# A change to a kernel

A Trainium2 kernel in raw Bass. Each change is traced through the code before it is run; then its result is given, and at the end why.

## The inputs

From the reference program:

~~~python
kernel_name = 'mk_decoder_postln_d1_seqx_r8_5a9664'
~~~

The reference program's inputs, by name, type and shape:

~~~text
x: float32 [64, 64, 128]
ctx_1024: float32 [64, 64, 128]
L0_attn_mask: bool [4, 256]
L0_attn_W_qk: float32 [128, 1024]
L0_attn_W_v: float32 [128, 128]
L0_attn_W_out: float32 [128, 128]
L0_attn_b_out: float32 [128]
L0_attn_conv: float32 [8, 21]
L0_xattn_w_igate: float32 [4, 384]
L0_xattn_b_igate: float32 [4]
L0_xattn_w_fgate: float32 [4, 384]
L0_xattn_b_fgate: float32 [4]
L0_xattn_ln_weight: float32 [128]
L0_ffn_shared_up: float32 [1, 128, 512]
L0_ffn_shared_down: float32 [1, 512, 128]
L0_ffn_routed_up: float32 [8, 128, 512]
L0_ffn_routed_down: float32 [8, 512, 128]
L0_ffn_router_w: float32 [128, 8]
~~~

## The kernel

This version passes the check below. Parts that the changes do not touch are left out, as marked.

~~~python
import concourse.bass as bass
from concourse import mybir
from contextlib import ExitStack
F32 = mybir.dt.float32
F32R = mybir.dt.float32r
BF16 = mybir.dt.bfloat16
I32 = mybir.dt.int32
ALU = mybir.AluOpType
ACT = mybir.ActivationFunctionType
AX = mybir.AxisListType
P = 128
B, S, D = 64, 64, 128
NT = B * S // P
GT = 4
NG = NT // GT
W = GT * P
H, DQ = 8, 64
DV = D // H
MAXPOS = 10
NH, DH = 4, 32
FF, E = 512, 8
# ... lines 22 to 31 stand in the diff
ROW = D + 2
GATE, DEST = D, D + 1
DUMP = 9
REG = B * S + P
NR = NG // 2
# ... lines 37 to 43 stand in the diff
    def __call__(self, ins):
        self.n += 1
        ins.then_inc(self.sem, 1)
        self.eng.wait_ge(self.sem, self.base + self.n)
    def start(self, base):
        self.base, self.n = base, 0
def pause(eng, sem, value, passed):
    eng.wait_ge(sem, value)
    eng.sem_inc(passed, 1)
def spread(ap, shape):
    return ap.unsqueeze(len(shape) - 1).broadcast_to(shape)
def decoder_layer(nc, x, ctx_in, w_qk, w_v, w_out, b_out, conv, w_ig, b_ig, w_fg, b_fg, ln_w,
                  sh_up, sh_down, ro_up, ro_down, router_w, out):
    es = ExitStack()
    def sb(name, shape, dt=F32):
        return es.enter_context(nc.sbuf_tensor(name, shape, dt))
    def sem(name):
        return es.enter_context(nc.semaphore(name))
    pair = es.enter_context(nc.psum_tensor("pair", [P, 2, 512], F32))
    bank = [pair[:, n, :] for n in range(2)]
# ... lines 64 to 66 left out
    out_tok = out.rearrange("(t a) s d -> (a s) t d", a=2)
    conv_pad = nc.dram_tensor("conv_pad", (H, P), F32, kind="Internal").ap()
    slots = nc.dram_tensor("slots", (E * REG + FILL_TILES * P, ROW), F32, kind="Internal").ap()
    routed = nc.dram_tensor("routed", (2 * B * S + DUMP * P, D), F32, kind="Internal").ap()
    tkr = sb("tkr", [P, NT, ROW])
    tok = tkr[:, :, 0:D]
    x2T = sb("x2T", [P, NT * P])
    total_in = sb("total_in", [P, NT, D])
    wup = sb("wup", [P, E * FF])
# ... lines 76 to 78 left out
    ident = sb("ident", [P, P])
# ... lines 80 to 94 left out
    HR = P // GT
# ... lines 96 to 105 left out
    prob = sb("prob", [P, GT, H * S])
# ... lines 107 to 111 left out
    vblk = sb("vblk", [P, GT * 8, 2, DV + 1])
# ... lines 113 to 116 left out
    stats = sb("stats", [P, GT, 6])
# ... lines 118 to 156 left out
    mvf = sb("mvf", [P, NT, 2])
# ... lines 158 to 164 left out
    hotb = sb("hotb", [P, RT, E], BF16)
    psum_e = sb("psum_e", [P, RT])
    p2nd = sb("p2nd", [P, RT])
# ... lines 168 to 191 stand in the diff
    toffi = sb("toffi", [1, ENTRIES], I32)
    prefill = x2T[:, 0:DUMP * ROW].rearrange("p (b r) -> p b r", r=ROW)
    shT = [qblk[a][:, :, :, :].rearrange("p n h s -> p (n h s)").rearrange("p (c w) -> p c w", w=W) for a in range(2)]
    NX = 2 * NP
    xr = [zbuf[:, n * ROW:(n + 1) * ROW] for n in range(NX)]
    yr = [rh[0][:, :, :, :].rearrange("p a h s -> p (a h s)")[:, n * D:(n + 1) * D] for n in range(4)]
    xrT = cT[0][:, 0:2 * P].rearrange("p (a d) -> p a d", a=2)
    wst = [a[:, :, :].rearrange("p a b -> p (a b)") for a in (decay, cmat)]
    wst_hi, wst_lo = ([w[:, 4 * q:4 * q + 4, :].rearrange("p a b -> p (a b)") for q in range(2)] for w in (wq_hi, wq_lo))
# ... lines 201 to 209 stand in the diff
    res_ok stat_ok mv_ok lnv_ok rstd_ok x1_ok asteps cs_ok x1T_ps x1T_ok cT_ps cT_ok g_ps
    vc_ps nrm_ok nsq_ok fabs_ok fexp_ok flog_ok igsteps rh_ok mrow_ok emx_ok floor_ok qblk_ok
    vals_ok vald_ok dd_ps decay_ok c_ok u_ps h_ok hsq_ok hva_ok hn_ok hln_ok hrs_ok res1_ok mv1_ok
# ... lines 213 to 234 stand in the diff
        return bank[5 if r < NR - 2 else 6][:, 264:264 + (RT + 1) * E]
    def up_bank(q, b):
        return bank[2 + 2 * q + b]
# ... lines 238 to 243 left out
    def _(sp):
# ... lines 245 to 261 left out
        sp.dma_start(conv_pad, cpad[:, :]).then_inc(s["stored"], 16)
        sp.wait_ge(s["stored"], 16)
        sp.dma_start(hankel, bass.AP(tensor=conv_pad.tensor, offset=0, ap=[[1, S], [P, H], [1, S]])).then_inc(s["ld_hank"], 16)
# ... lines 265 to 267 left out
        for n in range(FILL_TILES // DUMP):
            rows = slice(E * REG + n * DUMP * P, E * REG + (n + 1) * DUMP * P)
            if n > 0:
                sp.wait_ge(s["pr_ps"], 2 * n)
            sp.dma_start(slots[rows, :].rearrange("(b p) r -> p b r", p=P), prefill[:, :, :]).then_inc(s["st_out"], 16)
# ... lines 273 to 284 left out
        def second_copy(g):
# ... lines 286 to 289 left out
            sp.dma_start(tk1[:, r, 0:D], tok[:, r, :]).then_inc(s["tk_ok"], 16)
# ... lines 291 to 301 left out
        sp.dma_start(wup[:, :].rearrange("p (e f) -> p e f", e=E), ro_up.rearrange("e h f -> h e f")).then_inc(s["ld_wup"], 16)
# ... lines 303 to 308 left out
        def load_pair(p, m):
            row = sp.value_load(toffi[0:1, bass.ds(p, 1)], min_val=0, max_val=E * REG - 2 * P)
            both = zbuf[:, 2 * m * ROW:(2 * m + 2) * ROW].rearrange("p (a r) -> p a r", a=2)
            sp.dma_start(both, slots[bass.ds(row, 2 * P), :].rearrange("(a p) r -> p a r", p=P)).then_inc(ld_xr[m], 16)
        def pair_again(i, m):
            for n in (2 * m, 2 * m + 1):
                sp.wait_ge(sc_y[n % 4], 16 * (4 * i - 3 + n // 4))
            load_pair(i * NP + m, m)
# ... lines 317 to 320 left out
        def load_alone(t):
            n = t % NX
            sp.wait_ge(sc_y[n % 4], 16 * ((t - NX) // 4 + 1))
            row = sp.value_load(toffi[0:1, t - MATES:t - MATES + 1], min_val=0, max_val=E * REG + (SLOT_TILES - 1) * P)
            sp.dma_start(xr[n][:, :], slots[bass.ds(row, P), :]).then_inc(ld_xr[n // 2], 16)
        sp.wait_ge(s["toff_ok"], 1)
# ... lines 327 to 331 left out
        for e in range(E):
            row = sp.value_load(padi[0:1, e:e + 1], min_val=0, max_val=E * REG - P)
            sp.dma_start(slots[bass.ds(row, P), :], slots[E * REG + e * P:E * REG + e * P + P, :]).then_inc(s["stored"], 16)
        sp.wait_ge(s["toff_ok"], 2)
        sp.wait_ge(scat[NR - 2], 16 * 2 * RT)
# ... lines 337 to 362 stand in the diff
        st = Steps(pool, s["const_p"])
        def x_lo(g, q):
            pool.wait_ge(s["xhi_ok"], g + 1)
            if not isinstance(g, int) or g >= 2:
                pool.wait_ge(s["z_ps"], H * (g - 1))
            pool.wait_ge(s["xT_ok"], g + 1)
            pool.tensor_tensor(xT_lo[q][:, :], xTp[q][:, :], xT_hi[q][:, :], ALU.subtract).then_inc(s["xlo_ok"], 1)
# ... lines 370 to 376 left out
        st(pool.affine_select(out=ident[:, :], in_=ident[:, :], compare_op=ALU.not_equal, fill=1.0,
                              base=0, pattern=[[-1, P]], channel_multiplier=1))
        st(pool.memset(flip[:, :], 0.0))
        st(pool.affine_select(out=flip[:, :].rearrange("p (a s) -> p a s", a=2), in_=flip[:, :].rearrange("p (a s) -> p a s", a=2),
                              compare_op=ALU.not_equal, fill=1.0, base=1 - S, pattern=[[0, 2], [1, S]], channel_multiplier=1))
        st(pool.memset(trib[:, :], 1.0))
        st(pool.affine_select(out=trib[:, :], in_=trib[:, :], compare_op=ALU.is_gt, fill=0.0, base=0,
                              pattern=[[1, P]], channel_multiplier=-1))
# ... lines 385 to 393 left out
        st(pool.iota(io_full[:, :], [[2 * P, NT // 2]], base=2 * P - 1, channel_multiplier=0, allow_small_or_imprecise_dtypes=True))
        st(pool.iota(io_tau[:, :], [[1, ALONE]], base=0, channel_multiplier=0, allow_small_or_imprecise_dtypes=True))
        st(pool.iota(cum[:, 0, :], [[REG, E]], base=0, channel_multiplier=0, allow_small_or_imprecise_dtypes=True))
        st(pool.iota(tkr[:, :, :].bitcast(I32)[:, :, DEST], [[1, NT]], base=0, channel_multiplier=NT))
        bias_in(0)
        x_lo(1, 1)
        bias_in(1)
# ... lines 401 to 406 stand in the diff
            for n in range(2):
                x_lo(2 * i + n, n)
                bias_in(2 * i + n)
        mst = Steps(pool, s["mask_ok"])
        key = ident[:, :].rearrange("p (i r) -> p i r", i=GT)[:, :, HR // 2:HR]
        tiles = [P, 2 * GT, GT, HR // 2]
# ... lines 413 to 428 left out
        def weighted(g):
# ... lines 430 to 432 left out
            pool.tensor_tensor(hlw[:, :, :].rearrange("p (k h) d -> p k (h d)", k=GT),
                               hst[g % 2][:, :, :].rearrange("p (k h) d -> p k (h d)", k=GT),
                               lnw[:, :].unsqueeze(1).broadcast_to([P, GT, D]), ALU.mult).then_inc(s["hlw_ok"], 1)
        def rows_of(g):
# ... lines 437 to 440 left out
            for h in range(NH // 2, NH):
                pool.tensor_scalar(rh[g % 2][:, :, h, :], amax[:, :].rearrange("p (a s) -> p a s", a=2),
                                   row[:, NH + h:NH + h + 1], row[:, h:h + 1], ALU.mult, ALU.add).then_inc(s["rh_ok"], 1)
        def scatter(n):
# ... lines 445 to 449 left out
            pool.indirect_dma_start(slots, bass.IndirectOffsetOnAxis(ap=slot[:, k, t:t + 1], axis=0),
                                    (tkr, tk1)[k][:, t, :], None).then_inc(scat[g // 2], 16)
# ... lines 452 to 526 left out
        first = IN_B
# ... lines 528 to 559 left out
    def _(act):
# ... lines 561 to 621 left out
        def group_a(g, q, more, turn=True, first=False, front=False):
# ... lines 623 to 687 left out
        group_a(0, 0, True, first=True)
# ... lines 689 to 733 left out
        def group_b(g):
            now, before, last = 0 <= g < NG, 0 <= g - 1 < NG, 0 <= g - 2 < NG
            after, second = 0 <= g + 1 < NG, 0 <= g + 2 < NG
# ... lines 737 to 787 left out
        act.wait_ge(s["st_out"], 16 * (FILL_TILES // DUMP))
# ... lines 789 to 791 left out
        act.activation(sup_hi[:, :], sup[:, :], ACT.Copy).then_inc(s["xhi_ok"], 1)
# ... lines 793 to 819 left out
        def gelu(t, n):
            act.wait_ge(s["up_ps"], t + 1)
            act.activation(hT[:, n % 2, :], bank[2 + n % 2][:, :], ACT.Gelu).then_inc(s["hT_ok"], 1)
        def w_high(p, q):
            e = act.value_load(texpi[0:1, bass.ds(p, 1)], min_val=0, max_val=E - 1)
            if not (isinstance(p, int) and p < 2):
                act.wait_ge(s["up_ps"], 2 * p - 2)
            act.activation(wst_hi[q], wup[:, bass.ds(e * FF, FF)], ACT.Copy).then_inc(s["wq_ok"], 1)
        def rows_high(p, q):
            act.wait_ge(s["xr_ps"], 2 * p + 2)
            act.activation(xp_hi[q], bank[q][:, 0:2 * P], ACT.Copy).then_inc(s["xhi_ok"], 1)
        def gelu_pair(p, q):
            for b in range(2):
                act.wait_ge(s["up_ps"], 2 * p + b + 1)
                act.activation(prob[:, 2 * q + b, :], up_bank(q, b)[:, :], ACT.Gelu).then_inc(s["hT_ok"], 1)
        def pair_step(p, q, more=True):
            rows_high(p, q)
            gelu_pair(p - 1, 1 - q)
            if more:
                w_high(p + 1, 1 - q)
        act.wait_ge(s["ld_wup"], 16)
        act.wait_ge(s["toff_ok"], 3)
        w_high(0, 0)
        rows_high(0, 0)
# ... lines 844 to 874 stand in the diff
        def warm(n):
            for _ in range(n):
                mm(bank[4][:, 0:P], ident[:, :], ident[:, :], start=True, stop=True)
        def filler(b, n):
            for _ in range(n):
                mm(bank[b][:, 0:P], ident[:, :], ident[:, :], start=True, stop=True)
# ... lines 881 to 892 left out
        def z_mm(g, h):
# ... lines 894 to 900 left out
            mm(bank[4 + h % 2][:, :], wq_hi[:, h, :], xl[:, :], start=False, stop=True).then_inc(s["z_ps"], 1)
        def proj(g, k):
            pe.wait_ge(s["oT_ok"], GT * g + k + 1)
            mm(bank[2 + k % 2][:, 264:264 + D], oT[:, :], wo[:, :], start=True, stop=True).then_inc(s["pr_ps"], 1)
        def out_turn(g, k):
            pe.wait_ge(s["o_ok"], GT * g + k + 1)
            pe.transpose(bank[2 + k % 2][:, 136:136 + P], o[:, :], ident[:, :]).then_inc(s["oT_ps"], 1)
# ... lines 908 to 947 left out
        def group_a(g):
            more, first, last = g + 1 < NG, g == 0, g == NG - 1
# ... lines 950 to 1125 left out
        def ranks(r):
# ... lines 1127 to 1132 left out
            to = places(r)
            mm(to, one_row[:, :], cum[:, r, :].unsqueeze(1).broadcast_to([1, RT + 1, E]), start=True, stop=False,
               skip_group_check=True)
            mm(to[:, 0:RT * E], trib[:, :], hotb[:, :, :].rearrange("p t e -> p (t e)"), start=False, stop=False,
               skip_group_check=True)
# ... lines 1138 to 1151 left out
        def group_b(g):
            now, last = 0 <= g < NG, 0 <= g - 2 < NG
            after, second = 0 <= g + 1 < NG, 0 <= g + 2 < NG
# ... lines 1155 to 1192 left out
            if g == NG - 1:
                pe.wait_ge(s["c_ok"], NT - 1)
# ... lines 1195 to 1199 left out
        pe.wait_ge(s["res_ok"], NT + GT)
        for g in range(NG):
            group_b(g)
        def sh_down_mm(g):
            pe.wait_ge(s["sh_ok"], FC * g + FC)
            if g >= 2:
                pe.wait_ge(s["base_ok"], g - 1)
# ... lines 1207 to 1211 left out
        pe.wait_ge(s["c_ok"], NT)
# ... lines 1213 to 1230 left out
        def expert(t):
            return pe.value_load(texpi[0:1, bass.ds(t, 1)], min_val=0, max_val=E - 1)
        def loads(t):
            m = t % NX // 2
            return len(range(m, MATES, NP)) + len([u for u in range(2 * MATES, min(t + 2, SLOT_TILES)) if u % NX // 2 == m])
        def turn(t):
            if t % 2 == 0:
                pe.wait_ge(ld_xr[t % NX // 2], 16 * loads(t))
# ... lines 1239 to 1248 stand in the diff
            m.then_inc(s["up_ps"], 1)
        def down(t, n):
            e = expert(t - MATES)
            pe.wait_ge(s["hT_ok"], t + 1)
            if not (isinstance(t, int) and t < 2):
                pe.wait_ge(s["y_ok"], t - 1)
# ... lines 1255 to 1258 left out
        def turn_pair(p, m, i):
            pe.wait_ge(ld_xr[m], 16 * (i + 1))
            for a in range(2):
                if a == 0 and not (isinstance(p, int) and p < 2):
                    pe.wait_ge(s["xrT_ok"], 2 * p - 2)
                pe.transpose(bank[m % 2][:, a * P:(a + 1) * P], xr[2 * m + a][:, 0:D], ident[:, :]).then_inc(s["xr_ps"], 1)
        def up_pair(p, q):
            pe.wait_ge(s["wst_ok"], 2 * p + 2)
            pe.wait_ge(s["xrT_ok"], 2 * p + 2)
            for c in range(FC):
                b, k = c // 2, slice(c * P, (c + 1) * P)
                if c % 2 == 0 and not (isinstance(p, int) and p < 2):
                    pe.wait_ge(s["hT_ok"], 2 * p - 3 + b)
# ... lines 1272 to 1275 left out
                if c % 2 == 1:
                    m.then_inc(s["up_ps"], 1)
        def down_pair(p, q):
            e = expert(p)
            pe.wait_ge(s["hT_ok"], 2 * p + 2)
            for a in range(2):
                if not (isinstance(p, int) and p == 0):
                    pe.wait_ge(s["y_ok"], 2 * p + a - 1)
                for c in range(FC):
                    m = mm(bank[6 + a][:, 0:D], hTp[:, q, c // 2, c % 2, a, :],
                           wdn[:, bass.ds(e * (FC * D) + c * D, D)], start=(c == 0), stop=(c == FC - 1))
                m.then_inc(s["y_ps"], 1)
        def pair_step(p, m, i):
            if not (isinstance(p, int) and p < 2):
                turn_pair(p, m, i)
            if not (isinstance(p, int) and p < 1):
                up_pair(p - 1, (m - 1) % 2)
# ... lines 1293 to 1310 stand in the diff
        pe.wait_ge(s["sh_ok"], FC * (NG - 1) + 2)
        turn_pair(0, 0, 0)
        turn_pair(1, 1, 0)
        sh_down_mm(NG - 1)
        pe.wait_ge(s["ld_wdn"], 16)
        for p in range(NP):
            pair_step(p, p, 0)
        pe.wait_ge(s["toff_ok"], 3)
# ... lines 1319 to 1325 stand in the diff
        up_pair(MATES - 1, (MATES - 1) % 2)
        down_pair(MATES - 2, (MATES - 2) % 2)
        turn(first + 1)
        up(first, first)
        down_pair(MATES - 1, (MATES - 1) % 2)
        for t in range(first + 2, SLOT_TILES):
            turn(t)
            up(t - 1, t - 1)
            down(t - 2, t - 2)
# ... lines 1335 to 1343 stand in the diff
        tt, tsc, stt = dve.tensor_tensor, dve.tensor_scalar, dve.scalar_tensor_tensor
        dve.sem_inc(s["res_ok"], GT)
        dve.sem_inc(s["pT_ok"], 1)
        st = Steps(dve, s["vsteps"])
        dve.wait_ge(s["ld_conv"], 16)
        lo = S - 1 - MAXPOS
        nn = 2 * MAXPOS + 1
        dve.tensor_copy(cpad[:, lo:lo + nn], cin[:, :]).then_inc(s["cpad_ok"], 1)
        dve.tensor_copy(cpad[:, 0:lo], cin[:, 0:1].broadcast_to([H, lo])).then_inc(s["cpad_ok"], 1)
        dve.tensor_copy(cpad[:, lo + nn:P], cin[:, nn - 1:nn].broadcast_to([H, P - lo - nn])).then_inc(s["cpad_ok"], 1)
# ... lines 1354 to 1360 left out
        tt(xT_lo[0][:, :], bank[7][:, :], xT_hi[0][:, :], ALU.subtract).then_inc(s["xlo_ok"], 1)
        for w in range(2):
            for e in range(2):
                dve.wait_ge(s["wq_ok"], 2 * w + e + 1)
                stt(wq_cut[1][:, w, :, e, :], wqk_cut[:, w, :, e, :], DQ ** -0.5 if w == 0 else 1.0, wq_cut[0][:, w, :, e, :],
                    ALU.mult, ALU.subtract).then_inc(s["wqlo_ok"], 1)
# ... lines 1367 to 1391 left out
        def layernorm(g, mv_sem, rstd_sem, src, dst, done):
            dve.wait_ge(rstd_sem, g + 1)
            for k in range(GT):
                tsc(dst[:, k, :], src[:, k, :], mv[:, k, 0:1], rstd[:, k:k + 1],
                    ALU.subtract, ALU.mult).then_inc(done, 1)
# ... lines 1397 to 1448 left out
                dve.tensor_copy(al[0][r, k, :, :].rearrange("p a s -> p (a s)"), arow[r, :]).then_inc(s["keys_ok"], 1)
        def group_a(g, first=False, last=False):
# ... lines 1451 to 1474 left out
        group_a(0, first=True)
# ... lines 1476 to 1507 left out
        def variance(g):
# ... lines 1509 to 1511 left out
            stt(hva[:, :], hva[:, :], 1.0 / DH, nsq[:, :], ALU.mult, ALU.add).then_inc(s["hva_ok"], 1)
        def residual_b(g):
            dve.wait_ge(s["hrs_ok"], g + 1)
            dve.wait_ge(s["hlw_ok"], g + 1)
            tt(hlw[:, :, :], hlw[:, :, :], spread(hrs[:, :], [P, GT * NH, DH]), ALU.mult).then_inc(s["hn_ok"], 1)
            dve.wait_ge(s["hn_ok"], g + 1)
            h3 = hlw[:, :, :].rearrange("p (k h) d -> p k (h d)", k=GT)
            tt(res[:, :, :], h3, tok[:, g4(g * GT), :], ALU.add).then_inc(s["res1_ok"], 1)
            dve.wait_ge(s["res1_ok"], g + 1)
        def moments_b(g):
# ... lines 1522 to 1525 left out
            for k in range(GT):
                dve.bn_aggr(mv[:, k, :], stats[:, k, :]).then_inc(s["mv1_ok"], 1)
# ... lines 1528 to 1532 left out
        def route_logits(b):
            dve.wait_ge(s["lg_ok"], 2 * b + 2)
            r(dve.tensor_reduce(m8[:, :], lg[:, :, :], AX.X, ALU.max))
            tt(lg[:, :, :], lg[:, :, :], spread(m8[:, :], full), ALU.subtract).then_inc(s["lmax_ok"], 1)
# ... lines 1537 to 1551 left out
        def route_hot(b):
            r(tt(hot[:, 1, :, :], cand[:, :, :], spread(m8[:, :], full), ALU.is_equal))
            tt(hotb[:, :, :], hot[:, 0, :, :], hot[:, 1, :, :], ALU.add).then_inc(s["hotb_ok"], 1)
        def route_gates(b):
            c = slice(b * RT, b * RT + RT)
            r(dve.reciprocal(tkr[:, c, GATE], psum_e[:, :]))
            r(tt(tk1[:, c, GATE], p2nd[:, :], tkr[:, c, GATE], ALU.mult))
        def route_slots(b):
            dve.wait_ge(s["rank_ps"], b + 1)
            at = places(b)
            dve.tensor_copy(cum[:, b + 1, :], at[0:1, RT * E:(RT + 1) * E]).then_inc(s["cum_ok"], 1)
# ... lines 1563 to 1621 stand in the diff
            stt(total_in[:, r, :], tok[:, r, :], 2.0, bank[4 + g % 2][:, :].rearrange("p (k d) -> p k d", k=GT),
                ALU.mult, ALU.add).then_inc(s["base_ok"], 1)
        def head_sums(g):
            dve.wait_ge(s["cs_ok"], 16 * (g + 1))
            c3 = cs[g % 2][:, :, :].rearrange("p k (h d) -> p (k h) d", h=NH)
            bst(dve.tensor_reduce(vsum[:, :], c3, AX.X, ALU.add))
        def values_d(g):
            c3 = cs[g % 2][:, :, :].rearrange("p k (h d) -> p (k h) d", h=NH)
            stt(vals[g % 2][:, :, :, :].rearrange("p k h d -> p (k h) d")[:, :, 0:DH], spread(vsum[:, :], [P, GT * NH, DH]),
                -1.0 / DH, c3, ALU.mult, ALU.add).then_inc(s["vald_ok"], 1)
# ... lines 1632 to 1732 left out
        def x_out(t, n):
            dve.wait_ge(s["xr_ps"], t + 1)
            dve.tensor_copy(xrT[:, n % 2, :], bank[n % 2][:, 0:P]).then_inc(s["xrT_ok"], 1)
        def w_out(t, n):
            e = dve.value_load(texpi[0:1, bass.ds(t - MATES, 1)], min_val=0, max_val=E - 1)
            if t >= 2 * MATES + 2:
                pause(dve, s["up_ps"], t - 1, s["passed_dve"])
            dve.tensor_copy(wst[n % 2], wup[:, bass.ds(e * FF, FF)]).then_inc(s["wst_ok"], 1)
        def y_out(t, n, times):
            dve.wait_ge(s["y_ps"], t + 1)
            if not (isinstance(t, int) and t < 4):
                dve.wait_ge(sc_y[n % 4], 16 * times)
            tsc(yr[n % 4][:, :], bank[6 + n % 2][:, 0:D], xr[n % NX][:, GATE:GATE + 1], None,
                ALU.mult).then_inc(s["y_ok"], 1)
        def w_low(p, q):
            e = dve.value_load(texpi[0:1, bass.ds(p, 1)], min_val=0, max_val=E - 1)
            pause(dve, s["wq_ok"], 5 + p, s["passed_dve"])
            tt(wst_lo[q], wup[:, bass.ds(e * FF, FF)], wst_hi[q], ALU.subtract).then_inc(s["wst_ok"], 2)
        def rows_low(p, q):
            dve.wait_ge(s["xhi_ok"], 2 * NG + 2 + p)
            tt(xp_lo[q], bank[q][:, 0:2 * P], xp_hi[q], ALU.subtract).then_inc(s["xrT_ok"], 2)
        def pair_step(p, m, i):
            known = isinstance(p, int)
            rows_low(p, m % 2)
            if not known or p >= 2:
                t, n = 2 * p - 4, 2 * m - 4
                y_out(t, n, t // 4 if known else 4 * i + n // 4)
            if not known or p >= 1 and p + 1 < MATES:
                w_low(p + 1, (m + 1) % 2)
            if known and p + 1 == MATES:
                w_out(2 * MATES, 0)
            if not known or p >= 2:
                y_out(t + 1, n + 1, (t + 1) // 4 if known else 4 * i + (n + 1) // 4)
        dve.wait_ge(s["ld_wup"], 16)
        w_low(0, 0)
        rows_low(0, 0)
        w_low(1, 1)
# ... lines 1770 to 1779 stand in the diff
        w_out(first + 1, first + 1)
        y_out(first - 3, first - 3, (first - 3) // 4)
# ... lines 1782 to 1825 stand in the diff
        'L0_ffn_shared_up', 'L0_ffn_shared_down', 'L0_ffn_routed_up', 'L0_ffn_routed_down', 'L0_ffn_router_w']
def kernel(**inputs):
# ... lines 1828 to 1841 left out
~~~

## The check

Each version is built for the chip and then run in the instruction-level simulator with its race detector on. The run must end, and the outputs must be finite and agree with the reference within bounds. A version can fail by a data race, a semaphore race, a deadlock, NaN or inf, wrong values, a read of memory that it has not written, or a refusal by the build. The simulator fills memory that was never written with NaN and refuses most reads of bytes that still belong to an earlier tile.

## Change 1, to the kernel above

~~~diff
--- before.py
+++ after.py
@@ -22,10 +22,14 @@
 FC = FF // P
 FILL_TILES = 2 * NT + E
 SLOT_TILES = FILL_TILES - 1
-PAIRS = (8, 16, 25)
+PAIRS = (8, 16, 24)
 MATES = PAIRS[-1]
 ALONE = SLOT_TILES - 2 * MATES
 ENTRIES = MATES + ALONE
+EARLY = 3 * NT // 4
+EG = EARLY // GT
+FIRST_LATE = 2 * MATES + E
+BY_ACT = FIRST_LATE + 2
 NP = 8
 IN_B = 21
 IN_LOOP = IN_B + 32
@@ -37,7 +41,7 @@
 RT = 2 * GT
 BIG = 1e30
 LN_EPS = 1e-5
-N_CONST, N_TABLES, N_MASK = 16, 23, 17
+N_CONST, N_TABLES, N_MASK = 16, 26, 17
 class Steps:
     def __init__(self, eng, sem):
         self.eng, self.sem, self.base, self.n = eng, sem, 0, 0
@@ -168,24 +172,31 @@
     io_e = sb("io_e", [P, E])
     io_128 = sb("io_128", [1, NT])
     io_full = sb("io_full", [1, NT // 2])
+    io_even = sb("io_even", [1, NT // 2])
+    regs = sb("regs", [1, 2 * E])
     io_tau = sb("io_tau", [1, ALONE])
     io_reg = sb("io_reg", [1, E])
     cum = sb("cum", [1, NR + 1, E])
     one_row = sb("one_row", [1, P])
     sel = sb("sel", [P, 2, RT, E])
     slot = sb("slot", [P, 2, NT], I32)
-    one8 = sb("one8", [1, E])
+    one8 = sb("one8", [1, 2 * E])
     cnt = sb("cnt", [1, E])
     padi = sb("padi", [1, E], I32)
     gt = sb("gt", [1, E, NT])
     ntile = sb("ntile", [1, E])
-    ctile = sb("ctile", [1, E])
-    skip = sb("skip", [1, E])
-    capf = sb("capf", [1, E + 1])
+    ctile = sb("ctile", [1, 2 * E])
+    skip = sb("skip", [1, 2 * E])
+    capf = sb("capf", [1, 2 * E + 1])
     used = sb("used", [1, E + 1])
     more = sb("more", [1, E])
+    begin = sb("begin", [1, 2 * E + 1])
+    left = sb("left", [1, 2 * E])
+    step = sb("step", [1, 2 * E])
     tau0 = sb("tau0", [1, ALONE])
-    tcmp = sb("tcmp", [1, ALONE, E])
+    free = vblk[0:1, :, :, :].rearrange("p t a d -> p (t a d)")
+    tcmp = free[:, 0:ALONE * 2 * E].rearrange("p (n w) -> p n w", n=ALONE)
+    tlate = sb("tlate", [1, ALONE])
     texp = sb("texp", [1, ALONE])
     texpi = sb("texpi", [1, ENTRIES], I32)
     toff = sb("toff", [1, ALONE])
@@ -201,9 +212,10 @@
     xp_hi, xp_lo = ([w[1][:, q * 2 * P:(q + 1) * 2 * P] for q in range(2)] for w in (xT_hi, xT_lo))
     x2_hi, x2_lo = ([w[:, 4 * n:4 * n + 4, :].rearrange("p a b -> p (a b)") for n in range(2)] for w in (wq_hi, wq_lo))
     sup_hi, sup_lo = xT_hi[0], xT_lo[0]
-    hT = prob[:, 2:4, :]
+    hT = prob[:, 0:2, :]
     hTp = prob[:, :, :].rearrange("p (q b) (c a d) -> p q b c a d", q=2, c=2, a=2)
     y0, y1, fin = (a[:, :].rearrange("p (t d) -> p t d", d=D) for a in (wup, wdn, x2T))
+    y0e = tkr[:, :, :].rearrange("p t r -> p (t r)")[:, 0:EARLY * D].rearrange("p (t d) -> p t d", d=D)
     names = """ld_tok ld_tok1 ld_wqk ld_conv ld_hank bias_ok qzero_ok ld_attn ld_small ld_gw ld_wup ld_wdn ld_sh cpad_ok
     const_p const_v wq_ok read_ok prep_ps gw_ok vsteps xT_ps xT_ok xhi_ok xlo_ok
     wqlo_ok z_ps z_ok s_ps v_ps v_ok logit_ok exp_ok pT_ps pT_ok av_ps o_ok oT_ps oT_ok pr_ps
@@ -213,22 +225,25 @@
     rstd1_ok x2_ok bsteps x2T_ps lg_ps lg_ok lmax_ok lexp_ok tokb_ok lnd_ok fl_ps hlw_ok
     tk_ok x2e_ok shift_ok rsteps hotb_ok rank_ps cum_ok slot_ok cnt_ok toff_ok iota_ok
     pre_ok mask_ok shu_ps sh_ok shd_ps shk_ps base_ok xr_ps xrT_ok up_ps wst_ok hT_ok y_ps y_ok passed_pool
-    passed_dve keys_ok passed_pe mv2_ok rstd2_ok fina_ok find_ok tot_ps stored st_out""".split()
+    passed_dve keys_ok passed_pe mv2_ok rstd2_ok fina_ok find_ok tot_ps stored st_out early_ok wsa_ok""".split()
     s = {n: sem(n) for n in names}
     ld_xr = [sem(f"ld_xr{n}") for n in range(NP)]
     sc_y = [sem(f"sc_y{n}") for n in range(4)]
-    ld_y = [sem(f"ld_y{n}") for n in range(NG)]
+    ld_y = [sem(f"ld_y{n}") for n in range(EG)]
     scat = [sem(f"scat{n}") for n in range(NR)]
     al_ok = [sem(f"al_ok{k}") for k in range(GT)]
     def g4(t):
         return bass.ds(t, GT)
     SH_BANK = [0, 1, 7, 3]
-    FIN_BANK = [4, 5, 0, 1, 2, 3, 6, 7]
-    A_TILES = [(3, g + 1) for g in range(NG - 3)] + [(4, NG - 2), (0, NG - 2), (4, NG - 1)]
-    D_TILES = [(1, g + 1) for g in range(NG - 3)] + [(0, NG - 3), (4, NG - 2), (0, NG - 2)]
+    FIN_BANK = {EG: 4, EG + 1: 5}
+    A_TILES = [4, 4, 4, 4, 4, 0, 4, 2]
+    def a_done(g):
+        return len([n for n in range(g + 1) if A_TILES[n] > 0])
+    def d_done(g):
+        return len([n for n in range(g + 1) if A_TILES[n] < GT])
     def total(t):
         g, k = t // GT, t % GT
-        return bank[FIN_BANK[g]][:, k * D:(k + 1) * D]
+        return total_in[:, t, :] if g < EG else bank[FIN_BANK[g]][:, k * D:(k + 1) * D]
     def x_bank(g):
         return bank[4 if g == 0 else 0]
     def places(r):
@@ -337,26 +352,38 @@
         pair_loop(PAIRS[0] // NP, PAIRS[1] // NP)
         sp.wait_ge(s["toff_ok"], 3)
         sp.wait_ge(scat[NR - 1], 16 * 2 * RT)
+        sp.wait_ge(s["stored"], 16 * (1 + E))
         pair_loop(PAIRS[1] // NP, MATES // NP)
-        pair_again(MATES // NP, 0)
         sp.wait_ge(s["toff_ok"], 4)
-        sp.wait_ge(s["stored"], 16 * (1 + E))
         for t in range(2 * MATES, SLOT_TILES):
             load_alone(t)
+        def sums_in(g, first, second):
+            r = slice(g * GT, g * GT + GT)
+            for k, y in enumerate((first, second)):
+                sp.dma_start(y[:, r, :], routed[k * B * S:(k + 1) * B * S, :].rearrange("(p t) d -> p t d", t=NT)[:, r, :])\
+                    .then_inc(ld_y[g % EG], 16)
+        def result_out(g):
+            r = slice(g * GT, g * GT + GT)
+            if A_TILES[g] > 0:
+                sp.wait_ge(s["fina_ok"], a_done(g))
+            if A_TILES[g] < GT:
+                sp.wait_ge(s["find_ok"], d_done(g))
+            sp.dma_start(out_tok[:, r, :], fin[:, r, :]).then_inc(s["stored"], 16)
+        for n in range(4):
+            sp.wait_ge(sc_y[n], 16 * len(range(n, FIRST_LATE, 4)))
+        sp.wait_ge(s["base_ok"], NG)
+        for g in range(EG):
+            if g >= 3:
+                sp.wait_ge(ld_y[g - 3], 32)
+            sums_in(g, y0e, fin)
+        for g in range(2):
+            result_out(g)
         for n in range(4):
             sp.wait_ge(sc_y[n], 16 * len(range(n, SLOT_TILES, 4)))
-        for g in range(NG):
-            r = slice(g * GT, g * GT + GT)
-            if g >= 2:
-                sp.wait_ge(ld_y[max(g - 3, 0)], 32)
-            for k, y in enumerate((y0, y1)):
-                sp.dma_start(y[:, r, :], routed[k * B * S:(k + 1) * B * S, :].rearrange("(p t) d -> p t d", t=NT)[:, r, :])\
-                    .then_inc(ld_y[g], 16)
-        for g in range(NG):
-            r = slice(g * GT, g * GT + GT)
-            sp.wait_ge(s["fina_ok"], A_TILES[g][1])
-            sp.wait_ge(s["find_ok"], D_TILES[g][1])
-            sp.dma_start(out_tok[:, r, :], fin[:, r, :]).then_inc(s["stored"], 16)
+        for g in range(EG, NG):
+            sums_in(g, y0, y1)
+        for g in range(2, NG):
+            result_out(g)
         sp.wait_ge(s["stored"], 16 * (1 + E + NG))
     @block.gpsimd
     def _(pool):
@@ -401,6 +428,9 @@
         st(pool.memset(prefill[:, :, :], 0.0))
         pool.iota(prefill[:, :, :].bitcast(I32)[:, :, DEST], [[P, DUMP]], base=2 * B * S,
                   channel_multiplier=1).then_inc(s["pre_ok"], 1)
+        st(pool.iota(io_even[:, :], [[2 * P, NT // 2]], base=P, channel_multiplier=0, allow_small_or_imprecise_dtypes=True))
+        st(pool.memset(regs[:, :], float(REG)))
+        st(pool.memset(regs[:, E - 1:E], float((1 - E) * REG)))
         for q in range(2):
             pool.memset(qblk[q][:, :, :, :], 0.0).then_inc(s["qzero_ok"], 1)
         with pool.Fori(1, NG // 2) as i:
@@ -844,31 +874,38 @@
         w_high(1, 1)
         for p in range(1, NP):
             pair_step(p, p % 2)
-        with act.Fori(1, MATES // NP) as i:
-            for m in range(NP):
-                pair_step(NP * i + m, m % 2)
-        pair_step(MATES - 1, (MATES - 1) % 2, more=False)
+        for p in range(NP, MATES):
+            pair_step(p, p % 2, more=p + 1 < MATES)
         gelu_pair(MATES - 1, (MATES - 1) % 2)
+        def w_copy(t, n):
+            e = act.value_load(texpi[0:1, t - MATES:t - MATES + 1], min_val=0, max_val=E - 1)
+            act.wait_ge(s["up_ps"], t - 1)
+            act.activation(wst[n % 2], wup[:, bass.ds(e * FF, FF)], ACT.Copy).then_inc(s["wsa_ok"], 1)
         for t in range(2 * MATES, SLOT_TILES):
             gelu(t, t % 2)
+            if BY_ACT <= t + 2 < SLOT_TILES:
+                w_copy(t + 2, t)
         act.preload_act_table_set("natural_log_exp_and_others")
-        def last_rstd(g):
-            r = slice(g * GT, g * GT + GT)
-            act.wait_ge(s["mv2_ok"], GT * g + GT)
+        def last_rstd(n, lo, hi):
+            r = slice(lo * GT, hi * GT)
+            act.wait_ge(s["mv2_ok"], GT * hi)
             act.activation(lnf[:, r], mvf[:, r, 1], ACT.Ln, bias=eps[:, 0:1]).then_inc(s["lnv_ok"], 1)
-            act.wait_ge(s["lnv_ok"], 2 * NG + g + 1)
+            act.wait_ge(s["lnv_ok"], 2 * NG + n + 1)
             act.activation(rstdf[:, r], lnf[:, r], ACT.Exp, scale=-0.5).then_inc(s["rstd2_ok"], 1)
-        def last_act(g):
-            act.wait_ge(s["shift_ok"], min(g + 1, NG - 1))
-            for t in range(g * GT, g * GT + A_TILES[g][0]):
+        def last_act(g, shifts):
+            act.wait_ge(s["shift_ok"], shifts)
+            for t in range(g * GT, g * GT + A_TILES[g]):
                 m = act.activation(fin[:, t, :], total(t), ACT.Identity, scale=rstdf[:, t:t + 1], bias=shift[:, t:t + 1])
             m.then_inc(s["fina_ok"], 1)
-        last_rstd(0)
-        for g in range(NG - 2):
-            last_rstd(g + 1)
-            last_act(g)
-        last_rstd(NG - 1)
-        last_act(NG - 1)
+        last_rstd(0, 0, EG - 2)
+        for g in range(EG - 2):
+            last_act(g, 1)
+        last_rstd(1, EG - 2, EG)
+        last_act(EG - 2, 2)
+        last_rstd(2, EG, EG + 1)
+        last_act(EG, 3)
+        last_rstd(3, EG + 1, NG)
+        last_act(NG - 1, 4)
     @block.tensor
     def _(pe):
         mm = pe.matmul
@@ -1239,10 +1276,12 @@
             pe.wait_ge(s["xrT_ok"], max(t - 1, 2 * MATES))
             pe.transpose(bank[t % 2][:, 0:P], xr[t % NX][:, 0:D], ident[:, :]).then_inc(s["xr_ps"], 1)
         def up(t, n):
-            pe.wait_ge(s["wst_ok"], t + 1)
+            if t >= BY_ACT:
+                pe.wait_ge(s["wsa_ok"], t - BY_ACT + 1)
+            else:
+                pe.wait_ge(s["wst_ok"], t + 1)
             pe.wait_ge(s["xrT_ok"], t + 1)
-            if not (isinstance(t, int) and t < 2):
-                pe.wait_ge(s["hT_ok"], t - 1)
+            pe.wait_ge(s["hT_ok"], t - 1)
             for c in range(FC):
                 m = mm(bank[2 + n % 2][:, c * P:(c + 1) * P], wst[n % 2][:, c * P:(c + 1) * P], xrT[:, n % 2, :],
                        start=True, stop=True)
@@ -1293,18 +1332,12 @@
             if not (isinstance(p, int) and p < 2):
                 down_pair(p - 2, m % 2)
         def base_in(g):
-            if g == 0:
-                pe.wait_ge(s["base_ok"], NG)
-            if g == 2:
-                pe.wait_ge(s["xrT_ok"], SLOT_TILES)
-            if g == 4:
-                pe.wait_ge(s["hT_ok"], SLOT_TILES)
-            if g == 6:
-                pe.wait_ge(s["y_ok"], SLOT_TILES)
+            pe.wait_ge(s["base_ok"], NG)
+            pe.wait_ge(s["hT_ok"], 2 * MATES)
             mm(bank[FIN_BANK[g]][:, :], ident[:, :], total_in[:, g * GT:g * GT + GT, :], start=True, stop=False, skip_group_check=True)
         def sums(g):
             r = slice(g * GT, g * GT + GT)
-            pe.wait_ge(ld_y[g], 32)
+            pe.wait_ge(ld_y[g - EG], 64)
             mm(bank[FIN_BANK[g]][:, :], ident[:, :], y0[:, r, :], start=False, stop=False, skip_group_check=True)
             mm(bank[FIN_BANK[g]][:, :], ident[:, :], y1[:, r, :], start=False, stop=True, skip_group_check=True).then_inc(s["tot_ps"], 1)
         pe.wait_ge(s["toff_ok"], 1)
@@ -1319,7 +1352,6 @@
         with pe.Fori(PAIRS[0] // NP, MATES // NP) as i:
             for m in range(NP):
                 pair_step(i * NP + m, m, i)
-        pair_step(MATES - 1, (MATES - 1) % NP, MATES // NP)
         pe.wait_ge(s["toff_ok"], 4)
         first = 2 * MATES
         turn(first)
@@ -1335,9 +1367,9 @@
         up(SLOT_TILES - 1, SLOT_TILES - 1)
         down(SLOT_TILES - 2, SLOT_TILES - 2)
         down(SLOT_TILES - 1, SLOT_TILES - 1)
-        for g in range(NG):
+        for g in range(EG, NG):
             base_in(g)
-        for g in range(NG):
+        for g in range(EG, NG):
             sums(g)
     @block.vector
     def _(dve):
@@ -1563,59 +1595,83 @@
             r(tt(sel[:, :, :, :], at[:, 0:RT * E].rearrange("p (t e) -> p t e", e=E).unsqueeze(1).broadcast_to([P, 2, RT, E]),
                  hot[:, :, :, :], ALU.mult))
             dve.tensor_reduce(slot[:, :, b * RT:b * RT + RT], sel[:, :, :, :], AX.X, ALU.max).then_inc(s["slot_ok"], 1)
-        def tiles_of(rows, edge):
+        def tiles_of(rows, edge, to):
             r(tt(cnt[:, :], rows, io_reg[:, :], ALU.subtract))
             n = edge.shape[-1]
             r(tt(gt[:, :, 0:n], spread(cnt[:, :], [1, E, n]), edge[:, :].unsqueeze(1).broadcast_to([1, E, n]), ALU.is_gt))
-            r(dve.tensor_reduce(ntile[:, :], gt[:, :, 0:n], AX.X, ALU.add))
-        def table(lo, n, tau, unit):
-            tiles, to = [1, n, E], slice(lo, lo + n)
-            r(tt(tcmp[:, 0:n, :], ctile[:, :].unsqueeze(1).broadcast_to(tiles), spread(io_tau[:, 0:n], tiles), ALU.is_le))
-            r(dve.tensor_reduce(texp[:, 0:n], tcmp[:, 0:n, :], AX.X, ALU.add))
-            r(tsc(texp[:, 0:n], texp[:, 0:n], float(E - 1), None, ALU.min))
+            r(dve.tensor_reduce(to, gt[:, :, 0:n], AX.X, ALU.add))
+        def table(lo, n, tau, unit, lists):
+            w = lists * E
+            tiles, to = [1, n, w], slice(lo, lo + n)
+            r(tt(tcmp[:, 0:n, 0:w], ctile[:, 0:w].unsqueeze(1).broadcast_to(tiles), spread(io_tau[:, 0:n], tiles), ALU.is_le))
+            r(dve.tensor_reduce(texp[:, 0:n], tcmp[:, 0:n, 0:w], AX.X, ALU.add))
+            r(tsc(texp[:, 0:n], texp[:, 0:n], float(w - 1), None, ALU.min))
+            if lists == 2:
+                r(tsc(tlate[:, 0:n], texp[:, 0:n], float(E), float(E), ALU.is_ge, ALU.mult))
+                r(tt(texp[:, 0:n], texp[:, 0:n], tlate[:, 0:n], ALU.subtract))
             r(dve.tensor_copy(texpi[:, to], texp[:, 0:n]))
-            r(tt(tcmp[:, 0:n, :], tcmp[:, 0:n, :], skip[:, :].unsqueeze(1).broadcast_to(tiles), ALU.mult))
-            r(dve.tensor_reduce(toff[:, 0:n], tcmp[:, 0:n, :], AX.X, ALU.add))
+            r(tt(tcmp[:, 0:n, 0:w], tcmp[:, 0:n, 0:w], skip[:, 0:w].unsqueeze(1).broadcast_to(tiles), ALU.mult))
+            r(dve.tensor_reduce(toff[:, 0:n], tcmp[:, 0:n, 0:w], AX.X, ALU.add))
             r(stt(toff[:, 0:n], tau[:, 0:n], float(unit), toff[:, 0:n], ALU.mult, ALU.add))
             dve.tensor_copy(toffi[:, to], toff[:, 0:n]).then_inc(s["toff_ok"], 1)
-        def spend(n, first=False):
-            r(tsc(capf[:, 1:E + 1], ctile[:, :], float(n), None, ALU.min))
+        def spend(n, lists=1, first=False):
+            w = lists * E
+            r(tsc(capf[:, 1:w + 1], ctile[:, 0:w], float(n), None, ALU.min))
             if first:
                 r(tt(used[:, 0:E], capf[:, 1:E + 1], capf[:, 0:E], ALU.subtract))
             else:
-                r(tt(gt[:, :, 0], capf[:, 1:E + 1], capf[:, 0:E], ALU.subtract))
-                r(tt(used[:, 0:E], used[:, 0:E], gt[:, :, 0], ALU.add))
+                for k in range(lists):
+                    r(tt(more[:, :], capf[:, k * E + 1:(k + 1) * E + 1], capf[:, k * E:(k + 1) * E], ALU.subtract))
+                    r(tt(used[:, 0:E], used[:, 0:E], more[:, :], ALU.add))
         def first_table():
             dve.wait_ge(s["cum_ok"], NR // 2)
-            tiles_of(cum[:, NR // 2, :], io_full)
-            r(dve.tensor_tensor_scan(ctile[:, :], one8[:, :], ntile[:, :], 0.0, ALU.mult, ALU.add))
-            r(tsc(skip[:, :], ntile[:, :], -2.0 * P, float(REG), ALU.mult, ALU.add))
-            table(0, PAIRS[0], io_tau, 2 * P)
+            tiles_of(cum[:, NR // 2, :], io_full, ntile[:, :])
+            r(dve.tensor_tensor_scan(ctile[:, 0:E], one8[:, 0:E], ntile[:, :], 0.0, ALU.mult, ALU.add))
+            r(tsc(skip[:, 0:E], ntile[:, :], -2.0 * P, float(REG), ALU.mult, ALU.add))
+            table(0, PAIRS[0], io_tau, 2 * P, 1)
             r(dve.memset(capf[:, 0:1], 0.0))
             r(dve.memset(used[:, E:E + 1], 0.0))
+            r(dve.memset(begin[:, 2 * E:2 * E + 1], 0.0))
             spend(PAIRS[0], first=True)
-        def next_table(n, rows, edge, lo, count, unit):
-            tiles_of(rows, edge)
+        def second_table():
+            dve.wait_ge(s["cum_ok"], NR - 1)
+            tiles_of(cum[:, NR - 1, :], io_full, ntile[:, :])
             r(tt(more[:, :], used[:, 1:E + 1], used[:, 0:E], ALU.subtract))
             r(tsc(tau0[:, :], io_tau[:, :], used[:, 0:1], None, ALU.add))
             r(tt(ntile[:, :], ntile[:, :], used[:, 0:E], ALU.subtract))
-            r(dve.tensor_tensor_scan(ctile[:, :], one8[:, :], ntile[:, :], 0.0, ALU.mult, ALU.add))
+            r(dve.tensor_tensor_scan(ctile[:, 0:E], one8[:, 0:E], ntile[:, :], 0.0, ALU.mult, ALU.add))
             r(tt(ntile[:, :], more[:, :], ntile[:, :], ALU.subtract))
-            r(tsc(skip[:, :], ntile[:, :], float(unit), float(REG), ALU.mult, ALU.add))
+            r(tsc(skip[:, 0:E], ntile[:, :], float(2 * P), float(REG), ALU.mult, ALU.add))
+            dve.wait_ge(s["toff_ok"], 1)
+            table(PAIRS[0], PAIRS[1] - PAIRS[0], tau0, 2 * P, 1)
+            spend(PAIRS[1] - PAIRS[0])
+        def two_lists(n, lo, count, unit):
+            r(dve.tensor_tensor_scan(ctile[:, :], one8[:, :], left[:, :], 0.0, ALU.mult, ALU.add))
+            r(tt(step[:, :], begin[:, 1:2 * E + 1], begin[:, 0:2 * E], ALU.subtract))
+            r(tt(step[:, :], step[:, :], left[:, :], ALU.subtract))
+            r(stt(skip[:, :], step[:, :], float(unit), regs[:, :], ALU.mult, ALU.add))
+            r(tsc(tau0[:, :], io_tau[:, :], begin[:, 0:1], None, ALU.add))
             dve.wait_ge(s["toff_ok"], n)
-            table(lo, count, tau0, unit)
-        def second_table():
-            dve.wait_ge(s["cum_ok"], NR - 1)
-            next_table(1, cum[:, NR - 1, :], io_full, PAIRS[0], PAIRS[1] - PAIRS[0], 2 * P)
-            spend(PAIRS[1] - PAIRS[0])
+            table(lo, count, tau0, unit, 2)
         def third_table():
             dve.wait_ge(s["cum_ok"], NR)
             dve.tensor_copy(padi[:, :], cum[:, NR, :]).then_inc(s["cnt_ok"], 1)
-            next_table(2, cum[:, NR, :], io_full, PAIRS[1], MATES - PAIRS[1], 2 * P)
-            spend(MATES - PAIRS[1])
-            r(tsc(used[:, 0:E], used[:, 0:E], 2.0, None, ALU.mult))
+            r(dve.tensor_copy(begin[:, 0:E], used[:, 0:E]))
+            tiles_of(cum[:, NR - 1, :], io_even, begin[:, E:2 * E])
+            tiles_of(cum[:, NR, :], io_even, left[:, E:2 * E])
+            r(tt(left[:, 0:E], begin[:, E:2 * E], begin[:, 0:E], ALU.subtract))
+            r(tt(left[:, E:2 * E], left[:, E:2 * E], begin[:, E:2 * E], ALU.subtract))
+            two_lists(2, PAIRS[1], MATES - PAIRS[1], 2 * P)
+            spend(MATES - PAIRS[1], lists=2)
+            r(tsc(begin[:, 0:E], used[:, 0:E], 2.0, None, ALU.mult))
         def alone_table():
-            next_table(3, cum[:, NR, :], io_128, MATES, ALONE, P)
+            tiles_of(cum[:, NR - 1, :], io_128, left[:, 0:E])
+            tiles_of(cum[:, NR, :], io_128, left[:, E:2 * E])
+            r(tt(left[:, 0:E], left[:, 0:E], begin[:, 0:E], ALU.subtract))
+            r(tsc(left[:, 0:E], left[:, 0:E], 0.0, None, ALU.max))
+            r(tt(begin[:, E:2 * E], begin[:, 0:E], left[:, 0:E], ALU.add))
+            r(tt(left[:, E:2 * E], left[:, E:2 * E], begin[:, E:2 * E], ALU.subtract))
+            two_lists(3, MATES, ALONE, P)
         def base(g):
             dve.wait_ge(s["shd_ps"], g + 1)
             r = slice(g * GT, g * GT + GT)
@@ -1770,10 +1826,8 @@
         base(7)
         for p in range(1, NP):
             pair_step(p, p, 0)
-        with dve.Fori(1, MATES // NP) as i:
-            for m in range(NP):
-                pair_step(i * NP + m, m, i)
-        pair_step(MATES - 1, (MATES - 1) % NP, MATES // NP)
+        for p in range(NP, MATES):
+            pair_step(p, p % NP, p // NP)
         first = 2 * MATES
         x_out(first, first)
         y_out(first - 4, first - 4, (first - 4) // 4)
@@ -1782,44 +1836,73 @@
         x_out(first + 1, first + 1)
         y_out(first - 2, first - 2, (first - 2) // 4)
         y_out(first - 1, first - 1, (first - 1) // 4)
+        def early_add(q):
+            if q % 2 == 0:
+                dve.wait_ge(ld_y[q // 2], 32)
+            r = slice(2 * q, 2 * q + 2)
+            tt(y0e[:, r, :], y0e[:, r, :], fin[:, r, :], ALU.add).then_inc(s["early_ok"], 1)
+        def early_total(q):
+            dve.wait_ge(s["early_ok"], 2 * q + 1)
+            r = slice(2 * q, 2 * q + 2)
+            tt(total_in[:, r, :], y0e[:, r, :], total_in[:, r, :], ALU.add).then_inc(s["early_ok"], 1)
+        def early_stats(q):
+            dve.wait_ge(s["early_ok"], 2 * q + 2)
+            if q >= 2:
+                dve.wait_ge(s["mv2_ok"], 2 * (q - 1))
+            for k in range(2):
+                m = dve.bn_stats(stats[:, 2 * (q % 2) + k, :], total(2 * q + k))
+            m.then_inc(s["stat_ok"], 1)
+        def early_mean(q):
+            dve.wait_ge(s["stat_ok"], NT + q + 1)
+            for k in range(2):
+                dve.bn_aggr(mvf[:, 2 * q + k, :], stats[:, 2 * (q % 2) + k, :]).then_inc(s["mv2_ok"], 1)
         for t in range(first + 2, SLOT_TILES):
-            w_out(t, t)
+            if t < BY_ACT:
+                w_out(t, t)
             x_out(t, t)
+            q = t - FIRST_LATE - 5
+            if 0 <= q < 2 * EG:
+                early_add(q)
+            if 0 <= q - 1 < 2 * EG:
+                early_mean(q - 1)
             y_out(t - 2, t - 2, (t - 2) // 4)
+            if 0 <= q < 2 * EG:
+                early_total(q)
+                early_stats(q)
+        in_loop = SLOT_TILES - FIRST_LATE - 5
+        early_mean(in_loop - 1)
         y_out(SLOT_TILES - 2, SLOT_TILES - 2, (SLOT_TILES - 2) // 4)
         y_out(SLOT_TILES - 1, SLOT_TILES - 1, (SLOT_TILES - 1) // 4)
         def statistics(g):
-            dve.wait_ge(s["tot_ps"], g + 1)
-            if g >= 1:
-                dve.wait_ge(s["mv2_ok"], GT * g)
+            dve.wait_ge(s["tot_ps"], g - EG + 1)
+            dve.wait_ge(s["mv2_ok"], GT * g)
             for k in range(GT):
                 m = dve.bn_stats(stats[:, k, :], total(g * GT + k))
             m.then_inc(s["stat_ok"], 1)
-            pause(dve, s["stat_ok"], NT + g + 1, s["passed_dve"])
+            pause(dve, s["stat_ok"], NT + EG + g + 1, s["passed_dve"])
             for k in range(GT):
                 dve.bn_aggr(mvf[:, g * GT + k, :], stats[:, k, :]).then_inc(s["mv2_ok"], 1)
-        def shifts(g):
-            r = slice(g * GT, g * GT + GT)
-            dve.wait_ge(s["rstd2_ok"], g + 1)
+        def shifts(n, lo, hi):
+            r = slice(lo * GT, hi * GT)
+            dve.wait_ge(s["rstd2_ok"], n + 1)
             stt(shift[:, r], mvf[:, r, 0], -1.0, rstdf[:, r], ALU.mult, ALU.mult).then_inc(s["shift_ok"], 1)
-        def fourth(g, lo, hi):
-            if g != NG - 2:
-                dve.wait_ge(s["fina_ok"], A_TILES[g][1])
-            for t in range(g * GT + lo, g * GT + hi):
+        def rest(g):
+            for t in range(g * GT + A_TILES[g], g * GT + GT):
                 m = tsc(fin[:, t, :], total(t), mvf[:, t, 0:1], rstdf[:, t:t + 1], ALU.subtract, ALU.mult)
-            if hi == GT:
-                m.then_inc(s["find_ok"], 1)
-        statistics(0)
-        for g in range(1, NG):
-            statistics(g)
-            if g != NG - 1:
-                shifts(g - 1)
-            if 2 <= g < NG - 1:
-                fourth(g - 2, GT - 1, GT)
-        dve.wait_ge(s["rstd2_ok"], NG - 1)
-        fourth(NG - 2, 0, 1)
-        shifts(NG - 1)
-        fourth(NG - 2, 1, GT)
+            m.then_inc(s["find_ok"], 1)
+        shifts(0, 0, EG - 2)
+        for q in range(in_loop, 2 * EG):
+            early_add(q)
+            early_total(q)
+            early_stats(q)
+            early_mean(q)
+        shifts(1, EG - 2, EG)
+        rest(EG - 1)
+        statistics(EG)
+        shifts(2, EG, EG + 1)
+        statistics(NG - 1)
+        shifts(3, EG + 1, NG)
+        rest(NG - 1)
     es.close()
 _INS = ['x', 'ctx_1024', 'L0_attn_W_qk', 'L0_attn_W_v', 'L0_attn_W_out', 'L0_attn_b_out', 'L0_attn_conv',
         'L0_xattn_w_igate', 'L0_xattn_b_igate', 'L0_xattn_w_fgate', 'L0_xattn_b_fgate', 'L0_xattn_ln_weight',
~~~

### Trace

1. Hunks in order. NT=32, NG=8, E=8, NP=8, RT=8, NR=4, SLOT_TILES=71.
- Constants: MATES 25→24, ALONE 21→23, ENTRIES 47, EARLY=24, EG=6, FIRST_LATE=56, BY_ACT=58; N_TABLES 23→26.
- Buffers: new `io_even`, `regs`, `begin`, `left`, `step`, `tlate`; `tcmp` becomes a view of `vblk` partition 0; `hT` moves to `prob[:, 0:2]`; `y0e` is a view of `tkr`.
- Semaphores: `early_ok`, `wsa_ok`; `ld_y` shrinks to 6. `FIN_BANK` = {6:4, 7:5}; `total` reads `total_in` for g<6.
- SP: `stored` wait moved earlier, early loads into `y0e` and `fin`, `result_out`.
- Pool: three table instructions.
- ACT: pair loop unrolled, `w_copy`, new final normalisation.
- PE: `up` waits on `wsa_ok` from t=58; `base_in`, `sums` for g=6,7 only.
- DVE: two-list tables, early sums inside the alone loop, new tail.

2. Pool tables. Three `st(...)` calls are added and 23→26 rises by three, but the `st` call on `prefill` just before them is the 24th, so 26 stops short of the last `regs` memset, which DVE's `mask_ok` wait covers instead. `regs` gets two memsets, and each `st` call waits for completion. `one8` is now 16 wide; its initialisation is left out.

3. `tcmp` needs 23·16=368 floats; `vblk` holds 32·2·17=1088 per partition. Is `vblk` still in use? `first_table` writes it after `cum_ok` ≥ 2. The readers of `vblk` are left out, so nothing follows from this.

4. `begin`, `left`: `begin[16]` is set in `first_table`. `third_table` writes `begin[0:8]`, `begin[8:16]`, `left[8:16]`, `left[0:8]` before `two_lists` reads them. `spend(lists=2)` writes `capf[1:17]`; `capf[0]` was zeroed. All reads find written bytes.

5. SP `stored` wait 16·9=144: 16 from `conv_pad`, 128 from the pad copies, both issued earlier by SP. Met. The final 16·17 counts eight `result_out` stores.

6. `w_copy`. ACT after `gelu(t)` calls `w_copy(t+2, t)` for t=56..68, so `wsa_ok` reaches 13. `up(70)` needs 70−58+1=13. `w_copy(58,56)` writes `wst[0]` after `up_ps` ≥ 57, which is `up(56)`, the last reader. `up(58,58)` reads `wst[0]` after `wsa_ok` ≥ 1. `w_out` covers 48..57, so `wst_ok` is 58 for `up(57)`. `texpi` index t−24=34..46 <47. Is ACT ordered after `alone_table` writes those entries? PE waits `toff_ok` ≥ 4 before `turn(48)`, and `gelu(56)` waited `up_ps` ≥ 57, which carries that order.

7. `hT` move. Last pair is 23, q=1, using `prob[:, 2:4]`; pair 22 uses `prob[:, 0:2]`. `gelu(48)` writes `prob[:,0]` after `up_ps` ≥ 49. PE issues `down_pair(22)` before `up(48)`, and matmuls complete in program order per the Trainium skill, "TensorE: Matmul & The Clock Gate". `up(48)` writes bank 2, read by `gelu_pair(22)`, covered by `hT_ok` ≥ 47. `up(49)`, bank 3, waits 48. `base_in` into banks 4, 5 waits `hT_ok` ≥ 48, after `gelu_pair(23)`, and `base_ok` ≥ 8.

8. Early loads. SP waits `sc_y[n]` ≥ 16·14, tiles below 56, after `load_alone(70)`, which itself waits `sc_y[2]` ≥ 16·((70−16)//4+1)=224. `y0e` overwrites `tkr`, read by the scatters: SP waited `scat[2]`, `scat[3]`; the waits on `scat[0]`, `scat[1]` are left out. `base` reads `tok` and `base_ok` ≥ 8 covers it. `fin` is `x2T`; its matmul readers precede `base`.

9. Does the early read of `routed` meet later scatters? Source is `routed.rearrange("(p t) d -> p t d", t=32)[:, r, :]`, rows p·32+t for t<24. Tiles 56..70 scatter `yr` rows into `routed` by DEST, with SP not waiting for them. Safety depends on those tiles holding only tokens with t ≥ 24 (round 3) or dump rows. List one holds leftover rows counted at `cum[3]`. In `third_table`, `io_even` has edges 128, 384, …, so an expert with c early rows gets pairs for every c>128+256j; the leftover per expert is at most 128 rows, one tile, if the eight pair entries absorb list one. Early rows total 2·24·128=6144, exactly 24 pairs' worth. If list one holds more than 8 pairs, one pair remains unspent per excess. The pairs counted satisfy Σ round(c/256). With all counts near 768: those in 641..896 give 3, total 24; tables one and two spend 16, eight remain. Experts with 3 pairs and c>768 leave one tile each, at most 8, positions 48..55. If Σ exceeds 24, each unspent pair adds up to two tiles; an expert rounded up leaves none otherwise. Early tiles total at most 48+7 or 48+8, and each spent early pair covers two nonempty tiles since c>128+256j. So 24 early pairs leave at most 8; fewer early pairs means all spent, leaving at most 8. Tiles from 56 hold no early rows. How the detector footprints an indirect scatter, the Trainium skill does not say.

10. DVE loop and deadlock. q=t−61: `early_add(0)` at t=61 waits `ld_y[0]` ≥ 32, needing SP past `load_alone(70)` and `sc_y` for tile 55. `y_out(55)` occurs at t=57, earlier. in_loop=10; t=70 gives q=9, needing `ld_y[4]`; SP's issue needs only `ld_y[1]`. No cycle.

11. Counts. `early_ok`: add q gives 2q+1, total gives 2q+2. `early_add(q+1)` follows `early_stats(q)`, which waited 2q+2, so values are unambiguous. `early_stats(q)` reuses slots of q−2 and waits `mv2_ok` ≥ 2(q−1). `early_mean(q)` waits `stat_ok` ≥ 32+q+1, the base NT kept. After 12, `statistics(6)` waits 32+6+6+1=45=32+12+1, `statistics(7)` 46. `mv2_ok` waits 24, 28 match.

12. Final normalisation. `last_rstd(0)` waits `mv2_ok` ≥ 16, tiles 0..15. `last_act(0..3)` overwrite `fin` tiles 0..15, read by `early_add(0..7)`, ordered through that chain. `last_act(4)` follows `mv2_ok` ≥ 24. `rest(5)` follows `shifts(1)` with `rstd2_ok` ≥ 2. `fina_ok` order 0,1,2,3,4,6,7 gives `a_done` 5, 6, 7 for g=4,6,7; `d_done(5)`=1, `d_done(7)`=2.

13. PSUM in the tail. g=7: `last_act(7)` reads bank 5 tiles 28, 29 after `shift_ok` ≥ 4. `rest(7)` reads bank 5 tiles 30, 31 straight after `shifts(3)`, which raises `shift_ok` to 4. The removed `fourth` carried `dve.wait_ge(s["fina_ok"], ...)` whenever ACT shared the group; `rest` has no wait. Both read all 128 partitions of bank 5, `total(t)` being `bank[5][:, k*D:(k+1)*D]`. The Trainium skill, "PSUM — Partial Sum Buffer", states that a ScalarE read and a VectorE read of one bank × quadrant collide, disjoint columns included. Both are released by the same `shifts(3)`, and nothing orders them. Bank 4 is clean: `last_act(6)` follows `statistics(6)` via `shift_ok` 3.

14. Late loads. `ld_y[0]`, `ld_y[1]` go 32→64; DVE's waits on 32 precede through `sc_y`. `y0` in `wup` is written after all `sc_y`, which follow `w_copy(70)` via `up(70)`. `result_out(0,1)` precede the final `sc_y` waits and need `shifts(0)`, which follows `y_out(70)`; no dependence on later SP work.

15. Weighing. Counts, waits and table writes close. The early `routed` read is safe by construction of the lists, with the detector's view unknown, and any report there is also a data race. The unordered ACT and DVE reads of bank 5 in step 13 are present on every schedule. The forecast is a PSUM bank conflict between `last_act(7)` and `rest(7)`.

Verdict before the run: it fails with a data race (chance of passing: 30 in 100).

### Result

The version failed with a data race.

~~~text
PsumBankConflict: PSUM bank conflict (core 0): Activation READ(bank5) and the earlier DVE READ(bank5) both use PSUM bank 5, partitions 0-31, and nothing orders them: the earlier instruction is DVE instruction #999 and engine Activation is only synchronized with DVE instructions through #997.
Prior Instruction I-11232 : DVE TensorScalarPtr out=[dt.float32@x2T_set+3968:[[4096, 128], [1, 128]]] in=[dt.float32@bank5_set+384:[[512, 128], [1, 128]], dt.float32@mvf_set+62:[[64, 128], [1, 1]], dt.float32@rstdf_set+31:[[32, 128], [1, 1]]] op0=AluOpType.subtract reverse0=False op1=AluOpType.mult reverse1=False apply_transpose=False is_tensor_scalar_addr=False is_scalar_tensor_tensor=False is_tensor_tensor_scan=False negate_second_output=False  update:S[find_ok]++1
Current Instruction I-3610 : ACT Activation wait:S[shift_ok]>=4 out=[dt.float32@x2T_set+3584:[[4096, 128], [1, 128]]] in=[dt.float32@bank5_set:[[512, 128], [1, 128]], dt.float32@shift_set+28:[[32, 128], [1, 1]], dt.float32@rstdf_set+28:[[32, 128], [1, 1]], 0] func=ActivationFunctionType.Identity 
~~~

## Trying a fix

Step 13 found this fault: DVE instruction #999, the `rest(7)` read of `bank5_set+384` (tile 31), and the Activation read at `bank5_set` (tile 28), which waits `shift_ok` ≥ 4, are the pair it names. `rest` has to wait for `fina_ok` ≥ `a_done(g)` wherever ACT shares the group.

~~~diff
--- before.py
+++ after.py
@@ -1888,4 +1888,6 @@
             stt(shift[:, r], mvf[:, r, 0], -1.0, rstdf[:, r], ALU.mult, ALU.mult).then_inc(s["shift_ok"], 1)
         def rest(g):
+            if A_TILES[g] > 0:
+                dve.wait_ge(s["fina_ok"], a_done(g))
             for t in range(g * GT + A_TILES[g], g * GT + GT):
                 m = tsc(fin[:, t, :], total(t), mvf[:, t, 0:1], rstdf[:, t:t + 1], ALU.subtract, ALU.mult)
~~~

`rest(7)` now starts only after `last_act(7)` raises `fina_ok` to 7, so the two reads of bank 5 are ordered. `last_act(7)` needs only `shift_ok` 4, which `shifts(3)` raises before the new wait, so no cycle arises. `rest(5)` shares nothing with ACT and gets no wait. The failing run had reached the last normalisation, so what stays open is mainly the last stores and the output comparison with its two-list tables. Chance of passing: 88 in 100.

The patched version passed the check.

The run confirms that the new wait removes the reported conflict and that no second fault was hidden behind it; the patched version was not run on a chip. The patch cures the fault and gives up the overlap of `last_act(7)` with `rest(7)`, while group 7 stays split between the engines. `A_TILES[7]` = 4 without the call `rest(NG - 1)` would be another place to mend.

## Why change 1 failed

Two engines on one bank × quadrant collide, read against read and disjoint columns included: the Trainium skill, "PSUM — Partial Sum Buffer". Before the change, ACT and DVE shared groups 0 to 4 only, three tiles and one, and `fourth` waited on `fina_ok` there. Groups 5 and 7 were ACT's alone and group `NG - 2` was DVE's alone, so they needed no such wait. The change splits group 7 two and two, and `rest` had no wait. Where the reads overlap, a chip raises `PSUM_COLLISION` and readers mostly get wrong data.

The trace in hindsight. Step 13 decided it, and it holds. Steps 2, 3 and 8 rested on left-out lines: the `one8` initialisation, the readers of `vblk`, and the waits on `scat[0]` and `scat[1]`. Step 9 left the detector's view of the scatter open, and it placed the tiles of list one first, from position 48, without tracing that order through `two_lists` and `table`. The patch touches none of those lines, and the patched version passes the check on these inputs.

To carry over. When a change splits the evacuation of PSUM results between ScalarE and VectorE, map each engine's tiles to bank × quadrant and check that the two engines' accesses to a shared bank × quadrant are ordered, by a direct wait or through a chain of waits, read against read included. Check this first where a removed block, such as `fourth`, carried that wait.
